# A change to a kernel

A Trainium2 kernel in raw Bass. Each change is traced through the code before it is run; then its result is given, and at the end why.

## The kernel

This version passes the check below. Parts that the changes do not touch are left out, as marked.

~~~python
from contextlib import ExitStack
import numpy as np
import concourse.bass as bass
from concourse import mybir
F32 = mybir.dt.float32
F32R = mybir.dt.float32r
BF16 = mybir.dt.bfloat16
I32 = mybir.dt.int32
U32 = mybir.dt.uint32
ALU = mybir.AluOpType
ACT = mybir.ActivationFunctionType
AX = mybir.AxisListType
P = 128
D = 512
# ... lines 15 to 18 left out
S = 256
T = B * S
NT = T // P
BT = S // P
class Count:
    def __init__(self, base=0, step=1):
        self.base, self.step, self.n = base, step, 0
    def inc(self, k=1):
        self.n += k
        return k * self.step
# ... lines 29 to 32 left out
    def __init__(self, filled, freed, items, before=0):
        assert items % len(filled) == 0 and before % len(filled) == 0
        self.before = before // len(filled)
        self.filled, self.freed, self.k, self.per = filled, freed, len(filled), items // len(filled)
# ... lines 37 to 49 left out
    def sem(name):
        taken.append(nc.alloc_semaphore(prefix + name))
        return taken[-1]
# ... lines 53 to 55 left out
def rsqrt_steps(eng, sem, c, v, y, a, h):
    eng.wait_ge(sem, c.now)
    eng.tensor_scalar(a.bitcast(I32), v.bitcast(I32), 1, None, ALU.arith_shift_right).then_inc(sem, c.inc())
    eng.tensor_scalar(h, v, -0.5, None, ALU.mult).then_inc(sem, c.inc())
    eng.wait_ge(sem, c.now)
    eng.tensor_scalar(y.bitcast(I32), a.bitcast(I32), -1.0, float(0x5F3759DF), ALU.mult, ALU.add).then_inc(sem, c.inc())
# ... lines 62 to 67 left out
        eng.scalar_tensor_tensor(out=y, in0=a, scalar=1.5, in1=y, op0=ALU.add, op1=ALU.mult).then_inc(sem, c.inc())
def layer_norm_scales(eng, sem, c, x, st, w, out, tiles=slice(0, NT)):
# ... lines 70 to 73 left out
def layer_norm_scalars(eng, sem, c, st, w, out, tiles=slice(0, NT)):
# ... lines 75 to 77 left out
    eng.tensor_tensor(w[1], st[:, :, 1], st[:, :, 4], ALU.subtract).then_inc(sem, c.inc())
    eng.tensor_tensor(w[2], st[:, :, 1], st[:, :, 4], ALU.add).then_inc(sem, c.inc())
    eng.wait_ge(sem, c.now)
    eng.scalar_tensor_tensor(out=w[1], in0=w[1], scalar=0.25, in1=w[1],
                             op0=ALU.mult, op1=ALU.mult).then_inc(sem, c.inc())
    eng.wait_ge(sem, c.now)
    eng.scalar_tensor_tensor(out=w[0], in0=w[0], scalar=1.0 / D, in1=w[1],
                             op0=ALU.mult, op1=ALU.add).then_inc(sem, c.inc())
# ... lines 86 to 90 left out
    eng.scalar_tensor_tensor(out=out[:, :, 1], in0=w[2], scalar=-0.5, in1=w[3],
                             op0=ALU.mult, op1=ALU.mult).then_inc(sem, c.inc())
# ... lines 93 to 98 left out
        self.I = wg.shape[2]
# ... lines 100 to 124 left out
def setup(nc, core, g_xattn, g_ffn):
    with ExitStack() as ctx:
        graw = ctx.enter_context(nc.sbuf_tensor("graw", [P, 4], F32))
        sem = semaphores(nc, ctx, "su_")
# ... lines 129 to 136 left out
        def _(eng):
            eng.memset(core.ident[:, :], 0.0).then_inc(zeroed, 1)
            eng.wait_ge(zeroed, 1)
            eng.affine_select(out=core.ident[:, :], in_=core.ident[:, :], compare_op=ALU.not_equal, fill=1.0,
                              base=0, pattern=[[-1, P]], channel_multiplier=1)
# ... lines 142 to 145 left out
def split_weights(nc, name, parts, raw, sync, vector, gpsimd, scalar=None):
    with ExitStack() as ctx:
        sem = semaphores(nc, ctx, name)
# ... lines 149 to 172 left out
        def _(eng):
            gpsimd[0](eng)
            for i in range(len(parts)):
                _, hi, lo, r = views(i)
                eng.wait_ge(hi_done, i + 1)
                eng.tensor_tensor(lo, r, r32(hi), ALU.subtract).then_inc(free, 1)
# ... lines 179 to 183 left out
def rope_tables(nc, ctx, pos, CS):
    HALF = 4
# ... lines 186 to 190 left out
    sb = lambda name, shape, dt=F32: ctx.enter_context(nc.sbuf_tensor(name, shape, dt))
# ... lines 192 to 195 left out
    sem = semaphores(nc, ctx, "rt_")
# ... lines 197 to 217 left out
        eng.scalar_tensor_tensor(out=A, in0=U, scalar=-HI, in1=A, op0=ALU.mult, op1=ALU.add).then_inc(vdone, c.inc())
        eng.wait_ge(vdone, c.now)
        eng.scalar_tensor_tensor(out=A, in0=U, scalar=-LO, in1=A, op0=ALU.mult, op1=ALU.add).then_inc(vdone, c.inc())
# ... lines 221 to 238 left out
def rope_attention(nc, core, ctx_d, pos, Wq, Wkv, Wout, bout, gate, add_column, columns_added, split):
    H, HD = 32, 16
    R = 2 * HD
    PAIRS = H // 2
    HALF = PAIRS // 2
# ... lines 244 to 286 left out
    with ExitStack() as ctx:
        sb = lambda name, shape, dt=F32: ctx.enter_context(nc.sbuf_tensor("a_" + name, shape, dt))
        sem = semaphores(nc, ctx, "a_")
        wq, wkv, wo = sb("wq", [P, KD, D]), sb("wkv", [P, KC, 2 * D]), sb("wo", [P, KD, D])
        CS = sb("cs", [P, NT, 2, 2 * 8])
        lnsc, llw = sb("lnsc", [P, NT, 2]), sb("llw", [P, 5, NT])
        brow, blow, bias = sb("brow", [1, D]), sb("blow", [1, D], F32R), sb("bias", [2, D], F32R)
        one, ones = sb("one", [2, P]), sb("ones", [2, P], F32R)
# ... lines 295 to 303 left out
        Pr = sb("P", [P, NP_, BT, S])
# ... lines 305 to 314 left out
        consts, vseq = sem("consts"), sem("vseq")
# ... lines 316 to 321 left out
        turned, pt_done = [sem(f"turned{j}") for j in range(2)], [sem(f"pt_done{j}") for j in range(2)]
# ... lines 323 to 330 left out
        X = core.X
# ... lines 332 to 339 left out
        def ge(eng, s_, n):
            if n > 0:
                eng.wait_ge(s_, n)
# ... lines 343 to 416 left out
        def _(eng):
# ... lines 418 to 437 left out
            def split_piece(i):
# ... lines 439 to 447 left out
                eng.tensor_tensor(raw[:, 0:k * m], raw[:, 0:k * m], r32(high[:, 0:k * m]),
                                  ALU.subtract).then_inc(plow_done, 1)
# ... lines 450 to 462 left out
        def _(eng):
# ... lines 464 to 466 left out
            eng.sem_inc(all_scales, 1)
# ... lines 468 to 476 left out
            eng.tensor_tensor(blow[:, :], brow[:, :], r32(bias[0:1, :]), ALU.subtract).then_inc(bias_set, 1)
            def top(g, j):
                eng.wait_ge(scored[j], g + 1)
                eng.tensor_reduce(nm[:, g % 4, j, :], SC[j][:, :].rearrange("p (t k) -> p t k", t=BT),
                                  AX.X, ALU.max, negate=True).then_inc(topped, 1)
# ... lines 482 to 486 left out
            def turned_back(g):
                eng.wait_ge(turned[0], g + 1)
                until_weighted(eng, g)
                eng.tensor_copy(PT[:, 2 * g % NPT, :, :].rearrange("p t s -> p (t s)"), T_[0][:, :]).then_inc(pt_done[0], 1)
            def rotate(b, n):
# ... lines 492 to 506 left out
                eng.sem_inc(*freed(it))
            def low_part(b, n):
                eng.wait_ge(hi_done, 4 * b + n + 1)
                eng.tensor_tensor(part(n, 1), as_part(rot[:, n % 2, :]), part(n, 0), ALU.subtract).then_inc(lo_done, 1)
# ... lines 511 to 556 left out
        def _(eng):
# ... lines 558 to 566 left out
            def turned_back(g):
                eng.wait_ge(turned[1], g + 1)
# ... lines 569 to 627 left out
        def _(eng):
# ... lines 629 to 681 left out
            def scores(g):
# ... lines 683 to 690 left out
                for t in range(BT):
                    for half, q in enumerate((qT, qS)):
                        for j in range(2):
# ... lines 694 to 696 left out
                            if t == BT - 1 and half == 1:
                                m.then_inc(scored[j], 1)
            def turn_exponentials(g):
                for j in (1, 0):
# ... lines 701 to 706 left out
                    m.then_inc(turned[j], 1)
            def weighted(n):
# ... lines 709 to 719 left out
                for k in range(BT):
                    for odd in range(2):
                        for j in range(4):
                            h = OH * o + 2 * j + odd
                            at = (h // 2) * VW + odd * HD
                            m = eng.matmul(O[32 * j:32 * (j + 1), 0:S], V[b % 2][:, k, at:at + 2 * HD],
                                           PT[:, (OH * n + 2 * j + odd) % NPT, k, :],
                                           start=(k == 0 and odd == 0), stop=(k == BT - 1 and odd == 1))
# ... lines 728 to 745 left out
def expert_ffn(nc, core, w_gate, split, gate, Wq, Wk, Wv, Wkv_dca, Wo):
    E, K, I = w_gate.shape[0], 4, split.I
    J = 3
    TAIL = I - 2 * P
    SHARED = 2
    BLOCK = P
    DENSE = SHARED * NT
    NR = (T * K + E * (BLOCK - 1)) // BLOCK
    NU = DENSE + NR
# ... lines 755 to 757 left out
    GATE, UP, DOWN = KD * GE, KD * I, J * D
    RAW = GATE + UP + DOWN
    NW = 3
# ... lines 761 to 768 stand in the diff
            eng.wait_ge(sem, n)
    xn_rows = nc.dram_tensor("b_xn_rows", [T + BLOCK, D], F32, kind="Internal").ap()
    y_rows = nc.dram_tensor("b_y_rows", [T + BLOCK, D], F32, kind="Internal").ap()
    core.xn_rows, core.y_rows = xn_rows, y_rows
    slots = nc.dram_tensor("b_slots", [PADS + BLOCK, 2], F32, kind="Internal").ap()
    with ExitStack() as ctx:
        sb = lambda n, shape, dt=F32: ctx.enter_context(nc.sbuf_tensor("b_" + n, shape, dt))
# ... lines 776 to 782 stand in the diff
        ysb = sb("ysb", [P, RING, D])
        entry = sb("entry", [P, NR, 2])
        lnsc, lw = sb("lnsc", [P, NT, 2]), sb("lw", [P, 5, NT])
# ... lines 786 to 788 left out
        m1, s1 = sb("m1", [P, GT]), sb("s1", [P, GT])
# ... lines 790 to 792 left out
        earlier, ones = sb("earlier", [P, P], BF16), sb("ones", [P, P], BF16)
        none = sb("none", [P, GT * E], BF16)
        region_i, region = sb("region_i", [P, E], I32), sb("region", [P, E])
        expert_i, expert = sb("expert_i", [P, E], I32), sb("expert", [P, E])
        at_step_i, at_step = sb("at_step_i", [P, 1], I32), sb("at_step", [P, 1])
        token = sb("token", [P, NT, K], I32)
        slot, sel = sb("slot", [P, GT, E]), sb("sel", [P, GT, E])
        at_k = sb("at_k", [P, GT, K])
        at_i, at_u = sb("at_i", [P, GT, K], I32), sb("at_u", [P, NT, K], U32)
        ent = sb("ent", [P, NT, K, 2])
# ... lines 803 to 810 stand in the diff
        G = [ctx.enter_context(nc.psum_tensor(f"b_G{i}", [P, 512], F32)) for i in range(2)]
        U = ctx.enter_context(nc.psum_tensor("b_U", [P, 512], F32))
        AT = ctx.enter_context(nc.psum_tensor("b_AT", [P, 512], F32))
# ... lines 814 to 820 stand in the diff
            sem(n) for n in ("cleared", "zero_set", "empty_set", "rows_cleared", "slots_cleared")]
        consts = sem("consts")
        xn_ready, turned, x_hi, x_lo = sem("xn_ready"), sem("turned"), sem("x_hi"), sem("x_lo")
        g_done, up_done, silu_done, act_done = sem("g_done"), sem("up_done"), sem("silu_done"), sem("act_done")
        a_turned, a_hi, a_lo, y_done, y_free = (sem("a_turned"), sem("a_hi"), sem("a_lo"), sem("y_done"), sem("y_free"))
        shifted, exped, mask_ready, counted, counts_used = [
            sem(n) for n in ("shifted", "exped", "mask_ready", "counted", "counts_used")]
# ... lines 828 to 834 stand in the diff
        block = ctx.enter_context(nc.Block())
        CONSTS = 8
# ... lines 837 to 846 left out
        def loaded(eng, s):
            eng.wait_ge(gate_in[s % NW], 32 * (s // NW + 1))
            eng.wait_ge(rest_in[s % NW], 64 * (s // NW + 1))
        def rows_of(t):
            return slice(t * P, (t + 1) * P)
        @block.sync
        def _(eng):
            def weights(s):
                if s == NW or s == NW + 1:
                    eng.wait_ge(y_done, (s - NW + 1) * NT)
                if s > NW + 1:
                    used = eng.value_load(end_i[0:1, s - NW - SHARED:s - NW - SHARED + 1], min_val=DENSE, max_val=NU)
                    eng.wait_ge(y_done, used)
                for i, w in enumerate((wh, wl)):
                    r, p_ = r32(w[:, s % NW, :]), split.parts[s, i]
                    eng.dma_start(r[:, 0:GATE].rearrange("p (k n) -> p k n", k=KD)[:, :, 0:I],
                                  p_[:, 0:KD * I].rearrange("p (k n) -> p k n", k=KD)).then_inc(gate_in[s % NW], 16)
                for i, w in enumerate((wh, wl)):
                    r, p_ = r32(w[:, s % NW, :]), split.parts[s, i]
                    eng.dma_start(r[:, GATE:GATE + UP + 2 * D],
                                  p_[:, KD * I:2 * KD * I + 2 * D]).then_inc(rest_in[s % NW], 16)
                    if s == 0:
                        eng.wait_ge(cleared, 2 * NW)
                    eng.dma_start(r[0:TAIL, GATE + UP + 2 * D:RAW],
                                  p_[0:TAIL, 2 * KD * I + 2 * D:]).then_inc(rest_in[s % NW], 16)
            def routed_ready(s):
                loaded(eng, s)
                eng.sem_inc(routed_in, 1)
            def next_weights(i):
                j = i % 2
                if i < 4:
                    w = Wq[i * P:(i + 1) * P, :]
                elif i < 8:
                    w = (Wk, Wv)[j][(i - 4) // 2 * P:((i - 4) // 2 + 1) * P, :]
                elif i < 12:
                    w = Wkv_dca[(i - 8) // 2 * P:((i - 8) // 2 + 1) * P, j * D:(j + 1) * D]
                else:
                    w = Wo[(i - 12) * P:(i - 11) * P, :]
                eng.dma_start(core.X[:, i, :], w).then_inc(next_in, 16)
            def entries(r):
                ge(eng, entry_in[r % ENT], 16 * (r // ENT))
                at = eng.value_load(plan_i[0:1, 2, r:r + 1], min_val=0, max_val=PADS)
                eng.dma_start(entry[:, r, :], slots[bass.ds(at, BLOCK), :]).then_inc(entry_in[r % ENT], 16)
# ... lines 890 to 892 left out
            eng.dma_start(xn_rows[T:T + BLOCK, :], zero[:, :]).then_inc(rows_cleared, 16)
# ... lines 894 to 896 left out
            for q in range(PADS // (P * BLOCK)):
                eng.dma_start(flat[q], empty[:, :, :].rearrange("p r c -> p (r c)")).then_inc(slots_cleared, 16)
# ... lines 899 to 914 stand in the diff
                    weights(NW)
                if u == ENTRIES:
                    routed_ready(SHARED)
                    eng.wait_ge(plan_known, 1)
                    eng.wait_ge(ent_sent, 16 * NT * K)
                if ENTRIES <= u < DENSE:
                    for r in range(EARLY * (u - ENTRIES), EARLY * (u - ENTRIES + 1)):
                        entries(r)
                t = u - NT
                if NT <= u <= DENSE and t % 4 == 0 and t:
                    eng.wait_ge(y_free, u)
                    eng.dma_start(y_rows[(t - 4) * P:t * P, :].rearrange("(t p) d -> p t d", p=P),
# ... lines 927 to 944 stand in the diff
                for w in (wh, wl):
                    eng.memset(r32(w[:, i, GATE + UP + 2 * D:RAW]), 0.0).then_inc(cleared, 1)
            eng.memset(zero[:, :], 0.0).then_inc(zero_set, 1)
            eng.memset(empty[:, :, 0:1], 0.0).then_inc(empty_set, 1)
            eng.iota(empty[:, :, 1:2].bitcast(I32), pattern=[[1, BLOCK], [0, 1]], base=T,
# ... lines 950 to 954 left out
            eng.iota(region_i[:, :], pattern=[[REGION, E]], base=0, channel_multiplier=0).then_inc(consts, 1)
            eng.iota(expert_i[:, :], pattern=[[1, E]], base=0, channel_multiplier=0).then_inc(consts, 1)
            eng.iota(at_step_i[:, :], pattern=[[1, 1]], base=0, channel_multiplier=1).then_inc(consts, 1)
            eng.iota(third_i[:, :], pattern=[[3, 6]], base=3, channel_multiplier=0).then_inc(consts, 1)
            eng.iota(token[:, :, :], pattern=[[P, NT], [0, K]], base=0, channel_multiplier=1).then_inc(consts, 1)
            eng.wait_ge(consts, CONSTS + 1)
            eng.affine_select(out=tri[:, :, :], in_=tri[:, :, :], compare_op=ALU.is_gt, fill=0.0, base=0,
                              pattern=[[1, E], [-1, E]], channel_multiplier=0).then_inc(consts, 1)
            eng.affine_select(out=earlier[:, :], in_=earlier[:, :], compare_op=ALU.is_gt, fill=0.0, base=0,
                              pattern=[[1, P]], channel_multiplier=-1).then_inc(consts, 1)
            eng.memset(act[:, :, :], 0.0).then_inc(consts, 1)
            def send_entries(g):
                eng.wait_ge(ent_ready, g + 1)
                for t in range(GT * g, GT * g + GT):
                    for k in range(K):
                        eng.indirect_dma_start(
                            out=slots, out_offset=bass.IndirectOffsetOnAxis(ap=at_u[:, t, k:k + 1], axis=0),
# ... lines 972 to 1016 stand in the diff
            def weights_at(v):
                r = v - DENSE
# ... lines 1019 to 1022 left out
                if r == 0:
                    eng.wait_ge(plan_known, 1)
                at_unit[v] = eng.value_load(plan_i[0:1, 0, r:r + 1], min_val=0, max_val=NW - 1)
                needed = eng.value_load(plan_i[0:1, 1, r:r + 1], min_val=1, max_val=E)
# ... lines 1027 to 1041 left out
            def up_products(v):
                if v < DENSE:
# ... lines 1044 to 1070 left out
            def count_chosen(g):
# ... lines 1072 to 1080 left out
                if g == NG - 1:
                    for t in range(NT):
                        m = eng.matmul(totals, ones[:, :], mask[:, t, :], start=(t == 0), stop=(t == NT - 1))
# ... lines 1084 to 1090 stand in the diff
            for k in range(KD):
                m = eng.transpose(R[:, k * E:(k + 1) * E], gw[:, k * P:(k + 1) * P], core.ident[0:E, 0:E])
            m.then_inc(gw_turned, 1)
            for u in range(-2, NU):
                if u + 2 < NU:
                    turn_tokens(u + 2)
                if 0 <= u + 1 < NU:
# ... lines 1098 to 1100 left out
                if 0 <= u + 1 < NU:
# ... lines 1102 to 1109 left out
        def _(eng):
            def copy_out(v):
                r = v - DENSE
# ... lines 1113 to 1119 stand in the diff
                ge(eng, up_done, v - 1)
                eng.activation(xh[:, v % 2].rearrange("p k n -> p (k n)"), XT[:, :], ACT.Copy).then_inc(x_hi, 1)
            def acts_high(v):
# ... lines 1123 to 1132 left out
            eng.activation(wh[:, 0, 0:GATE].rearrange("p (k n) -> p k n", k=KD)[:, :, I:GE],
                           R[:, 0:KD * E].rearrange("p (k n) -> p k n", k=KD), ACT.Copy).then_inc(gw_ready, 1)
            for u in range(-2, NU + 1):
                if u - 1 >= DENSE:
                    copy_out(u - 1)
                if u + 2 < NU:
                    tokens_high(u + 2)
                if 0 <= u < NU:
                    acts_high(u)
                if 0 <= u + 1 < NU:
                    gate_silu(u + 1)
                if u >= 4 and u % GT == 0 and u // GT <= NG:
                    g = u // GT - 1
                    pg = p[:, GT * g:GT * g + GT, :]
                    eng.wait_ge(shifted, g + 1)
# ... lines 1148 to 1164 stand in the diff
                pads = lambda w: w[:, 0, 0:GATE].rearrange("p (k n) -> p k n", k=KD)[:, :, I:GE]
                eng.tensor_tensor(pads(wl), R[:, 0:KD * E].rearrange("p (k n) -> p k n", k=KD), r32(pads(wh)),
                                  ALU.subtract).then_inc(gw_ready, 1)
            def tokens_low(v):
                eng.wait_ge(x_hi, v + 1)
                ge(eng, up_done, v - 1)
                eng.tensor_tensor(xl[:, v % 2].rearrange("p k n -> p (k n)"), XT[:, :],
                                  r32(xh[:, v % 2]).rearrange("p k n -> p (k n)"), ALU.subtract).then_inc(x_lo, 1)
            def acts_low(v):
                eng.wait_ge(a_hi, v + 1)
                ge(eng, y_done, v - 1)
                eng.tensor_tensor(al[:, v % 2, :], AT[:, 0:J * P], r32(ah[:, v % 2, :]), ALU.subtract).then_inc(a_lo, 1)
# ... lines 1177 to 1183 left out
            def acts(v):
# ... lines 1185 to 1188 left out
                if v < DENSE:
                    eng.tensor_tensor(a, U[:, 0:I], s_, ALU.mult).then_inc(act_done, 1)
                else:
                    r = v - DENSE
# ... lines 1193 to 1195 left out
            def shift_logits(g):
# ... lines 1197 to 1199 left out
                eng.tensor_reduce(m1[:, :], l_, AX.X, ALU.max).then_inc(vseq, c.inc())
                eng.wait_ge(vseq, c.now)
                eng.tensor_tensor(p_, l_, bc(m1[:, :]), ALU.subtract).then_inc(shifted, 1)
            def probabilities(g):
                p_ = p[:, GT * g:GT * g + GT, :]
                eng.wait_ge(exped, g + 1)
                eng.tensor_reduce(s1[:, :], p_, AX.X, ALU.add).then_inc(vseq, c.inc())
                eng.wait_ge(vseq, c.now)
                eng.reciprocal(m1[:, :], s1[:, :]).then_inc(vseq, c.inc())
# ... lines 1209 to 1212 left out
            def ranks(g):
# ... lines 1214 to 1216 left out
                eng.tensor_reduce(rank[:, :, :], gt[:, :, :, :], AX.X, ALU.add).then_inc(vseq, c.inc())
# ... lines 1218 to 1220 left out
            def places(g):
# ... lines 1222 to 1228 left out
                for k in range(K):
                    eng.scalar_tensor_tensor(out=sel[:, :, :], in0=rank[:, :, :], scalar=float(k), in1=slot[:, :, :],
                                             op0=ALU.is_equal, op1=ALU.mult).then_inc(vseq, c.inc())
                    eng.wait_ge(vseq, c.now)
                    eng.tensor_reduce(at_k[:, :, k], sel[:, :, :], AX.X, ALU.add).then_inc(vseq, c.inc())
                    eng.wait_ge(vseq, c.now)
                    eng.scalar_tensor_tensor(out=sel[:, :, :], in0=rank[:, :, :], scalar=float(k), in1=p[:, tiles, :],
                                             op0=ALU.is_equal, op1=ALU.mult).then_inc(vseq, c.inc())
                    eng.wait_ge(vseq, c.now)
                    eng.tensor_reduce(ent[:, tiles, k, 0], sel[:, :, :], AX.X, ALU.add).then_inc(vseq, c.inc())
                    eng.wait_ge(vseq, c.now)
                eng.tensor_copy(at_u[:, tiles, :], at_k[:, :, :]).then_inc(vseq, c.inc())
                eng.tensor_copy(ent[:, tiles, :, 1].bitcast(I32), token[:, tiles, :]).then_inc(vseq, c.inc())
                eng.tensor_scalar(ent[:, tiles, :, 0], ent[:, tiles, :, 0], gate, None, ALU.mult).then_inc(vseq, c.inc())
                eng.wait_ge(vseq, c.now)
                eng.sem_inc(counts_used, 1)
                eng.sem_inc(ent_ready, 1)
            def make_plan():
                eng.tensor_scalar(nb_i[:, :], nb_i[:, :], 7, None, ALU.arith_shift_right).then_inc(vseq, c.inc())
# ... lines 1248 to 1250 left out
                eng.tensor_tensor(nb_p[:, :, :], tri[:, :, :], nb[:, :].unsqueeze(1).to_broadcast([P, E, E]),
                                  ALU.mult).then_inc(vseq, c.inc())
                eng.wait_ge(vseq, c.now)
# ... lines 1254 to 1259 stand in the diff
                eng.tensor_scalar(inside[:, 1, :], end[:, :], at_step[:, 0:1], None, ALU.is_le).then_inc(vseq, c.inc())
                eng.scalar_tensor_tensor(out=t_e[:, :], in0=base[:, :], scalar=-float(BLOCK), in1=region[:, :],
                                         op0=ALU.mult, op1=ALU.add).then_inc(vseq, c.inc())
# ... lines 1263 to 1287 stand in the diff
                if i < 4:
                    w = core.X[:, i, :].rearrange("p (h e) -> p h e", h=h)
                elif i < 6:
# ... lines 1291 to 1295 left out
                eng.tensor_reduce(next_mean[:, :], w, AX.X, ALU.add).then_inc(vseq, c.inc())
# ... lines 1297 to 1299 left out
                eng.tensor_tensor(w, w, next_mean[:, :].unsqueeze(2).to_broadcast([P, h, D // h]),
                                  ALU.subtract).then_inc(vseq, c.inc())
                eng.wait_ge(vseq, c.now)
            layer_norm_scalars(eng, vseq, c, core.st, lw, lnsc)
# ... lines 1304 to 1307 left out
            eng.tensor_copy(at_step[:, :], at_step_i[:, :]).then_inc(vseq, c.inc())
            eng.tensor_copy(third[:, :], third_i[:, :]).then_inc(vseq, c.inc())
            eng.wait_ge(vseq, c.now)
            for v in range(RING - 2):
                normed(v)
            for u in range(-2, NU + 1):
                if u + 4 < NT:
                    normed(u + 4)
                if u + 2 < NU:
                    tokens_low(u + 2)
                if 0 <= u < NU:
                    acts_low(u)
                if 0 <= u - 1 < DENSE:
                    add_shared(u - 1)
                if 0 <= u + 1 < NU:
# ... lines 1323 to 1335 left out
                if CENTRE <= u < CENTRE + 8:
                    centre_next(u - CENTRE)
def normed_attention(nc, core, weights, ctx_d, bq, bk, bv, bkv_dca, qn_w, qn_b, kn_w, kn_b,
                     kn_dca_w, kn_dca_b, bo_d, gate):
    H, HD = 16, 32
    DCA = 16
    MAIN = S - DCA
    MT = MAIN - P
    R = 64
    PAIRS = H // 2
    HALF = PAIRS // 2
# ... lines 1347 to 1383 left out
    with ExitStack() as ctx:
        sb = lambda name, shape, dt=F32: ctx.enter_context(nc.sbuf_tensor("c_" + name, shape, dt))
        sem = semaphores(nc, ctx, "c_")
        wq, wo = weights[:, 0:4, :], weights[:, 12:16, :]
        wkv, wdc = [weights[:, i:i + 4, :].rearrange("p (k s) d -> p k (s d)", k=KC) for i in (4, 8)]
        lnsc, st, llw = sb("lnsc", [P, NT, 2]), sb("st", [P, NT, 6]), sb("llw", [P, 5, NT])
# ... lines 1390 to 1408 left out
        Pr = sb("P", [P, NP_, BT, S])
# ... lines 1410 to 1417 left out
        T = [ctx.enter_context(nc.psum_tensor(f"c_T{i}", [P, 512], F32)) for i in range(2)]
# ... lines 1419 to 1421 left out
        consts, vseq = sem("consts"), sem("vseq")
# ... lines 1423 to 1433 left out
        turned, pt_done = [sem(f"turned{j}") for j in range(2)], [sem(f"pt_done{j}") for j in range(2)]
# ... lines 1435 to 1437 left out
        X = core.Xa
# ... lines 1439 to 1446 left out
        def ge(eng, s_, n):
            if n > 0:
                eng.wait_ge(s_, n)
# ... lines 1450 to 1468 left out
        def _(eng):
# ... lines 1470 to 1476 left out
            def spread_out(b, n, i):
# ... lines 1478 to 1481 left out
                for j in range(2):
                    if n == "q":
                        for r in (0, R):
                            eng.dma_start(r32(q4[r:r + R, j, pairs, :]),
                                          r32(qT[R * j:R * (j + 1), :, :])).then_inc(copied["q"], 16)
# ... lines 1487 to 1534 left out
        def _(eng):
# ... lines 1536 to 1542 left out
            eng.affine_select(out=main_row[:, 1, :], in_=main_row[:, 1, :], compare_op=ALU.is_ge, fill=0.0,
                              base=MT - 1, pattern=[[-1, P]], channel_multiplier=0).then_inc(consts, 1)
# ... lines 1545 to 1600 left out
        def _(eng):
            c = Count()
            def centred(w, k, n, rows=P):
                m = mean[0:rows, 0:k * n]
                eng.wait_ge(vseq, c.now)
                eng.tensor_reduce(m.rearrange("p (k h) -> p k h", k=k), w, AX.X, ALU.add).then_inc(vseq, c.inc())
# ... lines 1607 to 1609 left out
                eng.tensor_tensor(w, w, m.rearrange("p (k h) -> p k h", k=k).unsqueeze(3).to_broadcast([rows, k, n, HD]),
                                  ALU.subtract).then_inc(vseq, c.inc())
# ... lines 1612 to 1617 left out
            eng.sem_inc(first_scales, 1)
            one = lambda i: core.ident[0:4, i:i + 1]
            eng.scalar_tensor_tensor(out=low_row[:, :], in0=one(1), scalar=-1.0, in1=one(3),
                                     op0=ALU.mult, op1=ALU.subtract).then_inc(vseq, c.inc())
# ... lines 1622 to 1639 left out
            eng.sem_inc(all_scales, 1)
# ... lines 1641 to 1651 left out
            def denominators(g):
# ... lines 1653 to 1655 left out
                eng.tensor_reduce(den[:, h:h + 2, :, 1], Pr[:, i:i + 2, :, MAIN:S], AX.X, ALU.add).then_inc(vseq, c.inc())
                eng.wait_ge(vseq, c.now)
                eng.reciprocal(rec[:, h:h + 2, :, :], den[:, h:h + 2, :, :]).then_inc(rec_done, 1)
            def turned_back(g):
                eng.wait_ge(turned[0], g + 1)
                ge(eng, weighted_done, (g - NPT // 2) // 2 + 1)
                eng.tensor_copy(PT[:, 2 * g % NPT, :, :].rearrange("p t s -> p (t s)"), T[0][:, :]).then_inc(pt_done[0], 1)
            def squares_summed(b, n):
# ... lines 1664 to 1666 left out
                eng.tensor_reduce(ss[:, n * H:(n + 1) * H], sq[:, n % 2, :].rearrange("p (h e) -> p h e", h=H),
                                  AX.X, ALU.add).then_inc(ss_done, 1)
            def over_spread(b):
# ... lines 1670 to 1675 left out
                eng.sem_inc(spread, 1)
            def low_part(b, n):
                eng.wait_ge(hi_done, 4 * b + n + 1)
                eng.tensor_tensor(part(n, 1), as_part(cen[:, n, :]), part(n, 0), ALU.subtract).then_inc(lo_done, 1)
# ... lines 1680 to 1698 left out
            for s in range(FIRST, LAST):
# ... lines 1700 to 1720 left out
                if s == SCALES:
# ... lines 1722 to 1724 left out
                    eng.sem_inc(all_scales, 1)
# ... lines 1726 to 1737 left out
        def _(eng):
# ... lines 1739 to 1752 left out
            def turned_back(g):
                eng.wait_ge(turned[1], g + 1)
# ... lines 1755 to 1782 left out
            def deviations(b, n):
# ... lines 1784 to 1789 left out
                eng.sem_inc(We[number[b, n] % NW_], 1)
# ... lines 1791 to 1831 left out
        def _(eng):
# ... lines 1833 to 1902 left out
            def turn_exponentials(g):
                eng.wait_ge(p_ready, g + 1)
                for j in (1, 0):
# ... lines 1906 to 1910 left out
                    m.then_inc(turned[j], 1)
# ... lines 1912 to 1940 left out
def add_column(eng, core, table, scattered, c):
    if c:
        eng.wait_ge(scattered, 16 * c)
    eng.indirect_dma_start(out=table, out_offset=bass.IndirectOffsetOnAxis(ap=core.place_rows[:, c:c + 1], axis=0),
                           in_=core.place_sums[:, c, :], in_offset=None, compute_op=ALU.add).then_inc(scattered, 16)
def scatter_tables(nc, core, x, W, atoms, eaw, importance, mask_idx, table):
# ... lines 1947 to 1951 left out
    NW = 512
    with ExitStack() as ctx:
        sb = lambda n, shape, dt=F32: ctx.enter_context(nc.sbuf_tensor("st_" + n, shape, dt))
        sem = semaphores(nc, ctx, "st_")
# ... lines 1956 to 1967 left out
        m1, s1 = sb("m1", [E, 1]), sb("s1", [E, 1])
# ... lines 1969 to 1975 left out
        HALF = C // 2
# ... lines 1977 to 1981 left out
        x_in = [sem(f"x_in{q}") for q in range(4)]
        consts, vseq, aseq, eq_ready, eqm_ready, parts_ready, tb_done, delta_done, delta_used, wT_done, summed = [
            sem(n) for n in ("consts", "vseq", "aseq", "eq_ready", "eqm_ready", "parts_ready", "tb_done", "delta_done",
                             "delta_used", "wT_done", "summed")]
# ... lines 1986 to 1988 left out
        def _(eng):
# ... lines 1990 to 1996 left out
            for q in range(4):
                eng.dma_start(core.X[:, 4 * q:4 * q + 4, :], xf[:, 4 * q:4 * q + 4, :]).then_inc(x_in[q], 16)
# ... lines 1999 to 2005 left out
            for q in range(4):
                eng.wait_ge(x_in[q], 16)
        @block.gpsimd
        def _(eng):
            eng.memset(zeros[:, :], 0.0).then_inc(consts, 1)
            eng.memset(ones[:, :], 1.0).then_inc(consts, 1)
            eng.iota(dump_i[:, :], pattern=[[1, C]], base=H * H, channel_multiplier=C).then_inc(consts, 1)
            for i in range(2):
                half = slice(i * HALF, (i + 1) * HALF)
# ... lines 2015 to 2018 left out
        def _(eng):
# ... lines 2020 to 2023 left out
            eng.activation(ea[:, :], ea[:, :], ACT.Exp, bias=m1[:, 0:1], accum_out=s1[:, 0:1]).then_inc(aseq, 1)
# ... lines 2025 to 2032 left out
        def _(eng):
            c = Count()
            eng.wait_ge(loaded, 16)
            eng.tensor_reduce(m1[:, :], ea[:, :], AX.X, ALU.max, negate=True).then_inc(vseq, c.inc())
            eng.wait_ge(aseq, 1)
            eng.reciprocal(m1[:, :], s1[:, :]).then_inc(vseq, c.inc())
# ... lines 2039 to 2042 left out
            for i in range(2):
                half = slice(i * HALF, (i + 1) * HALF)
# ... lines 2045 to 2047 left out
            eng.tensor_scalar(at_col[:, :], idx_i[:, :], H - 1, 9, ALU.bitwise_and,
                              ALU.logical_shift_left).then_inc(vseq, c.inc())
# ... lines 2050 to 2123 left out
def routed_maps(nc, core, gate_w, table, out):
    E, K = gate_w.shape[0], 2
    BLOCK = P
    NR = (T * K + E * (BLOCK - 1)) // BLOCK
# ... lines 2128 to 2132 left out
    XR, RING, ENT = 8, 6, 8
    AHEAD = 4
# ... lines 2135 to 2137 left out
    def ge(eng, sem, n):
        if n > 0:
            eng.wait_ge(sem, n)
    xn_rows = core.xn_rows
    y_rows = nc.dram_tensor("d_y_rows", [K * T + PADS + SPARE * BLOCK, D], F32, kind="Internal").ap()
    slots = nc.dram_tensor("d_slots", [PADS + SPARE * BLOCK, C], F32, kind="Internal").ap()
    with ExitStack() as ctx:
        sb = lambda n, shape, dt=F32: ctx.enter_context(nc.sbuf_tensor("d_" + n, shape, dt))
        sem = semaphores(nc, ctx, "d_")
        M, Me = sb("M", [P, 2, D, E]), sb("Me", [P, E, KD, D])
        lnsc, lw = sb("lnsc", [P, NT, 2]), sb("lw", [P, 5, NT])
        xn, xg = core.X[:, 0:XR, :], core.X[:, XR:XR + RING, :]
# ... lines 2150 to 2152 left out
        m1, s1 = sb("m1", [P, GT]), sb("s1", [P, GT])
# ... lines 2154 to 2156 left out
        before, s8 = sb("before", [P, NG, E], BF16), sb("s8", [P, E])
        earlier, ones = sb("earlier", [P, P], BF16), sb("ones", [P, P], BF16)
# ... lines 2159 to 2162 left out
        at_step_i, at_step = sb("at_step_i", [P, 1], I32), sb("at_step", [P, 1])
        slot, sel = sb("slot", [P, GT, E]), sb("sel", [P, GT, E])
# ... lines 2165 to 2167 left out
        nb_i, nb, base, end = (sb("nb_i", [P, E], I32), sb("nb", [P, E]), sb("base", [P, E]), sb("end", [P, E]))
        nb_p, inside, t_e = sb("nb_p", [P, E, E]), sb("inside", [P, 2, E]), sb("t_e", [P, E])
        plan = sb("plan", [P, 6])
        plan_i = sb("plan_i", [1, 2, 64], I32)
        entry = sb("entry", [P, NR, C])
        ysb = sb("ysb", [P, RING, D])
        XT = [ctx.enter_context(nc.psum_tensor(f"d_XT{i}", [P, KD * P], F32)) for i in range(2)]
        LGT = ctx.enter_context(nc.psum_tensor("d_LGT", [E, GT * P], F32))
        LG = [ctx.enter_context(nc.psum_tensor(f"d_LG{i}", [P, GT * E], F32)) for i in range(2)]
        R = ctx.enter_context(nc.psum_tensor("d_R", [P, 512], F32))
# ... lines 2178 to 2183 left out
        empty_set, slots_cleared, consts, vseq = [sem(n) for n in ("empty_set", "slots_cleared", "consts", "vseq")]
        xn_ready, turned, copied, lg_done, lg_copied, lg_turned = [
            sem(n) for n in ("xn_ready", "turned", "copied", "lg_done", "lg_copied", "lg_turned")]
        xn_kept = [sem(f"xn_kept{i}") for i in range(XR)]
# ... lines 2188 to 2191 left out
        plan_ready, plan_turned, plan_known = sem("plan_ready"), sem("plan_turned"), sem("plan_known")
        entry_in, x_got = [sem(f"entry_in{i}") for i in range(ENT)], [sem(f"x_got{i}") for i in range(RING)]
        rows_turned, rows_copied, y_done, y_scaled = [
            sem(n) for n in ("rows_turned", "rows_copied", "y_done", "y_scaled")]
        y_sent = [sem(f"y_sent{i}") for i in range(RING)]
# ... lines 2197 to 2204 left out
        def _(eng):
            def entries(r):
                ge(eng, entry_in[r % ENT], 16 * (r // ENT))
                at = eng.value_load(plan_i[0:1, 1, r:r + 1], min_val=0, max_val=PADS + (SPARE - 1) * BLOCK)
                eng.dma_start(entry[:, r, :], slots[bass.ds(at, BLOCK), :]).then_inc(entry_in[r % ENT], 16)
# ... lines 2210 to 2243 left out
        def _(eng):
# ... lines 2245 to 2273 left out
            def gather(r):
                ge(eng, rows_turned, r - RING + 1)
                eng.wait_ge(entry_in[r % ENT], 16 * (r // ENT + 1))
                eng.indirect_dma_start(
                    out=xg[:, r % RING, :], out_offset=None, in_=xn_rows,
                    in_offset=bass.IndirectOffsetOnAxis(ap=entry[:, r, 1:2].bitcast(U32), axis=0)
                ).then_inc(x_got[r % RING], 16)
# ... lines 2281 to 2568 left out
def program(nc, x, ctx_1024, fside_BxSx2_0, g_xattn, g_ffn, *args):
    attn0, ffn0, attn1, ffn1, out = args[0:4], args[4:11], args[11:27], args[27:33], args[33]
    gate_w, W, atoms, atom_weights, importance, mask_idx = ffn1
    core = Core()
    table = nc.dram_tensor("table", [D * D + mask_idx.shape[0], atom_weights.shape[0]], F32, kind="Internal").ap()
    with ExitStack() as ctx:
        core.X = ctx.enter_context(nc.sbuf_tensor("X", [P, NT, D], F32))
        core.ident = ctx.enter_context(nc.sbuf_tensor("ident", [P, P], F32))
        core.gates = ctx.enter_context(nc.sbuf_tensor("gates", [P, 4], F32))
        core.st = ctx.enter_context(nc.sbuf_tensor("st", [P, NT, 6], F32))
# ... lines 2579 to 2591 left out
        core.Xa = ctx.enter_context(nc.sbuf_tensor("Xa", [P, NT, D], F32))
# ... lines 2593 to 2613 left out
~~~

## The check

Each version is built for the chip and then run in the instruction-level simulator with its race detector on. The run must end, and the outputs must be finite and agree with the reference within bounds. A version can fail by a data race, a semaphore race, a deadlock, NaN or inf, wrong values, a read of memory that it has not written, or a refusal by the build. The simulator fills memory that was never written with NaN and refuses most reads of bytes that still belong to an earlier tile.

## Change 1, to the kernel above

~~~diff
--- before.py
+++ after.py
@@ -761,8 +761,9 @@
     GT = 4
     NG = NT // GT
     RING, ENT = 4, 8
-    NEXT, CENTRE = DENSE + 12, DENSE + 24
-    ENTRIES, EARLY = 24, 5
+    XR, AHEAD = 8, 6
+    CENTRE = DENSE + 48
+    ENTRIES, EARLY = 26, 4
     assert split.shared == SHARED and 0 < TAIL <= P and K == 4 and NR <= P
     def ge(eng, sem, n):
         if n > 0:
@@ -776,7 +777,7 @@
         sem = semaphores(nc, ctx, "b_")
         sems = lambda n, k=2: [sem(f"{n}{c}") for c in range(k)]
         wh, wl = sb("wh", [P, NW, RAW], F32R), sb("wl", [P, NW, RAW], F32R)
-        xg = sb("xg", [P, RING, D])
+        xg = sb("xg", [P, XR, D])
         xh, xl = sb("xh", [P, 2, KD, P], F32R), sb("xl", [P, 2, KD, P], F32R)
         silu, act = sb("silu", [P, 2, I]), sb("act", [P, 2, J * P])
         ah, al = sb("ah", [P, 2, J * P], F32R), sb("al", [P, 2, J * P], F32R)
@@ -803,8 +804,9 @@
         nb_i, nb, base, end = (sb("nb_i", [P, E], I32), sb("nb", [P, E]), sb("base", [P, E]), sb("end", [P, E]))
         nb_p, inside, t_e = sb("nb_p", [P, E, E]), sb("inside", [P, 2, E]), sb("t_e", [P, E])
         third_i, third, past = sb("third_i", [P, 6], I32), sb("third", [P, 6]), sb("past", [P, 6])
-        plan = sb("plan", [P, 4])
-        plan_i = sb("plan_i", [1, 3, P], I32)
+        odd_i, odd, prior_i = sb("odd_i", [P, 1], I32), sb("odd", [P, 1]), sb("prior_i", [P, 1], I32)
+        plan = sb("plan", [P, 6])
+        plan_i = sb("plan_i", [1, 4, P], I32)
         end_i = sb("end_i", [1, E], I32)
         XT = ctx.enter_context(nc.psum_tensor("b_XT", [P, 512], F32))
         R = ctx.enter_context(nc.psum_tensor("b_R", [P, 512], F32))
@@ -814,7 +816,7 @@
         Y = [ctx.enter_context(nc.psum_tensor(f"b_Y{i}", [P, 512], F32)) for i in range(2)]
         counts = R[:, 0:GT * E]
         totals = R[:, GT * E:GT * E + E]
-        xn_kept, x_in, x_got = sems("xn_kept", RING), sems("x_in", RING), sems("x_got", RING)
+        xn_kept, x_in, x_got = sems("xn_kept", XR), sems("x_in", XR), sems("x_got", XR)
         gate_in, rest_in, routed_in = sems("gate_in", NW), sems("rest_in", NW), sem("routed_in")
         gw_in, gw_turned, gw_ready = sem("gw_in"), sem("gw_turned"), sem("gw_ready")
         cleared, zero_set, empty_set, rows_cleared, slots_cleared = [
@@ -828,7 +830,7 @@
         ent_ready, ent_sent = sem("ent_ready"), sem("ent_sent")
         plan_ready, plan_turned, plan_known = sem("plan_ready"), sem("plan_turned"), sem("plan_known")
         entry_in = sems("entry_in", ENT)
-        x_sent, y_sent = sem("x_sent"), sem("y_sent")
+        x_sent, y_sent, others_added = sem("x_sent"), sems("y_sent"), sem("others_added")
         next_in = sem("next_in")
         next_mean = sb("next_mean", [P, 16])
         vseq = sem("vseq")
@@ -899,16 +901,16 @@
             eng.dma_start(slots[PADS:PADS + BLOCK, :].rearrange("(o r) c -> o (r c)", o=1),
                           empty[0:1, :, :].rearrange("p r c -> p (r c)")).then_inc(slots_cleared, 16)
             for u in range(-4, DENSE + 1):
-                v = u + 4
-                if v < NT:
+                if u + 4 < NT:
+                    v = u + 4
                     eng.wait_ge(xn_ready, v + 1)
-                    eng.dma_start(xn_rows[rows_of(v), :], xg[:, v % RING, :]).then_inc(xn_kept[v % RING], 16)
-                elif v < DENSE:
-                    t = v - NT
-                    eng.wait_ge(turned, v - RING + 1)
-                    eng.wait_ge(xn_kept[t % RING], 16 * (t // RING + 1))
-                    eng.wait_ge(xn_kept[t % RING], 16 * NT // RING)
-                    eng.dma_start(xg[:, v % RING, :], xn_rows[rows_of(t), :]).then_inc(x_in[v % RING], 16)
+                    eng.dma_start(xn_rows[rows_of(v), :], xg[:, v % XR, :]).then_inc(xn_kept[v % XR], 16)
+                if NT <= u + AHEAD < DENSE:
+                    v = u + AHEAD
+                    eng.wait_ge(turned, v - XR + 1)
+                    for i in {(v - NT) % XR, v % XR}:
+                        eng.wait_ge(xn_kept[i], 16 * NT // XR)
+                    eng.dma_start(xg[:, v % XR, :], xn_rows[rows_of(v - NT), :]).then_inc(x_in[v % XR], 16)
                 if u in (2, 8):
                     weights(1 if u == 2 else 2)
                 if u == NT + 2:
@@ -927,18 +929,23 @@
                                   core.X[:, t - 4:t, :]).then_inc(x_sent, 16)
             weights(NW + 1)
             routed_ready(NW)
-            for r in range(EARLY * (DENSE - ENTRIES), NR):
+            first, half = EARLY * (DENSE - ENTRIES), (EARLY * (DENSE - ENTRIES) + NR) // 2
+            for r in range(first, half):
                 entries(r)
             routed_ready(NW + 1)
+            for r in range(half, NR):
+                entries(r)
             eng.wait_ge(x_sent, 64)
-            for i in range(16):
-                next_weights(i)
             for s in range(NW + 2, split.sets):
                 weights(s)
                 routed_ready(s)
+                if s < NW + 4:
+                    for i in range(8 * (s - NW - 2), 8 * (s - NW - 1)):
+                        next_weights(i)
             eng.wait_ge(rows_cleared, 32)
             eng.wait_ge(next_in, 256)
-            eng.wait_ge(y_sent, 16 * NR)
+            for q in range(2):
+                eng.wait_ge(y_sent[q], 16 * ((NR + 1 - q) // 2))
         @block.gpsimd
         def _(eng):
             for i in range(NW):
@@ -972,45 +979,51 @@
                             in_=ent[:, t, k, :], in_offset=None).then_inc(ent_sent, 16)
             def gather(v):
                 r = v - DENSE
-                eng.wait_ge(turned, v - RING + 1)
+                eng.wait_ge(turned, v - XR + 1)
                 eng.wait_ge(entry_in[r % ENT], 16 * (r // ENT + 1))
                 eng.indirect_dma_start(
-                    out=xg[:, v % RING, :], out_offset=None, in_=xn_rows,
+                    out=xg[:, v % XR, :], out_offset=None, in_=xn_rows,
                     in_offset=bass.IndirectOffsetOnAxis(ap=entry[:, r, 1:2].bitcast(U32), axis=0)
-                ).then_inc(x_got[v % RING], 16)
+                ).then_inc(x_got[v % XR], 16)
             def add_rows(v):
                 r = v - DENSE
+                if r:
+                    prior = eng.value_load(plan_i[0:1, 3, r:r + 1], min_val=16, max_val=16 * NR)
+                    eng.wait_ge(y_sent[1 - r % 2], prior)
+                    eng.sem_inc(others_added, 1)
+                ge(eng, y_sent[r % 2], 16 * (r // 2))
                 eng.wait_ge(y_free, v + 1)
-                ge(eng, y_sent, 16 * r)
                 eng.indirect_dma_start(
                     out=y_rows, out_offset=bass.IndirectOffsetOnAxis(ap=entry[:, r, 1:2].bitcast(U32), axis=0),
-                    in_=ysb[:, v % RING, :], in_offset=None, compute_op=ALU.add).then_inc(y_sent, 16)
+                    in_=ysb[:, v % RING, :], in_offset=None, compute_op=ALU.add).then_inc(y_sent[r % 2], 16)
             eng.wait_ge(slots_cleared, 16 * (E * REGION // (P * BLOCK) + 1))
             for g in range(NG):
                 send_entries(g)
             eng.wait_ge(rows_cleared, 32)
-            for i in range(RING):
-                eng.wait_ge(xn_kept[i], 16 * NT // RING)
-            for u in range(DENSE - 4, NU + 1):
-                if u + 4 < NU:
-                    gather(u + 4)
+            for i in range(XR):
+                eng.wait_ge(xn_kept[i], 16 * NT // XR)
+            eng.wait_ge(plan_known, 1)
+            for u in range(DENSE - AHEAD, NU + 1):
+                if u + AHEAD < NU:
+                    gather(u + AHEAD)
                 if u - 1 >= DENSE:
                     if u - 1 == DENSE:
                         eng.wait_ge(x_sent, 64)
                     add_rows(u - 1)
-            eng.wait_ge(y_sent, 16 * NR)
+            for q in range(2):
+                eng.wait_ge(y_sent[q], 16 * ((NR + 1 - q) // 2))
         @block.tensor
         def _(eng):
             def turn_tokens(v):
                 if v < NT:
                     eng.wait_ge(xn_ready, v + 1)
                 elif v < DENSE:
-                    eng.wait_ge(x_in[v % RING], 16 * (v // RING - NT // RING + 1))
+                    eng.wait_ge(x_in[v % XR], 16 * (v // XR - NT // XR + 1))
                 else:
-                    eng.wait_ge(x_got[v % RING], 16 * (v // RING - DENSE // RING + 1))
+                    eng.wait_ge(x_got[v % XR], 16 * (v // XR - DENSE // XR + 1))
                 ge(eng, x_lo, v)
                 for k in range(KD):
-                    m = eng.transpose(XT[:, k * P:(k + 1) * P], xg[:, v % RING, k * P:(k + 1) * P],
+                    m = eng.transpose(XT[:, k * P:(k + 1) * P], xg[:, v % XR, k * P:(k + 1) * P],
                                       core.ident[:, :])
                 m.then_inc(turned, 1)
             at_unit = {}
@@ -1084,7 +1097,7 @@
                 m.then_inc(counted, 1)
             def turn_plan():
                 eng.wait_ge(plan_ready, 1)
-                for i in range(3):
+                for i in range(4):
                     m = eng.transpose(R[0:1, i * P:(i + 1) * P], plan[:, i:i + 1], core.ident[:, :])
                 m.then_inc(plan_turned, 1)
             eng.wait_ge(gw_in, 16)
@@ -1113,7 +1126,8 @@
                 if r == 0:
                     eng.wait_ge(y_free, DENSE)
                 eng.wait_ge(y_done, v + 1)
-                ge(eng, y_sent, 16 * (r - RING + 1))
+                if r >= RING:
+                    eng.wait_ge(y_sent[r % 2], 16 * ((r - RING) // 2 + 1))
                 eng.activation(ysb[:, v % RING, :], Y[v % 2][:, :], ACT.Copy).then_inc(y_free, 1)
             def tokens_high(v):
                 eng.wait_ge(turned, v + 1)
@@ -1148,17 +1162,17 @@
                     eng.activation(pg, pg, ACT.Exp).then_inc(exped, 1)
                 if u == 22:
                     eng.wait_ge(plan_turned, 1)
-                    eng.activation(plan_i[:, :, :].rearrange("o a n -> o (a n)"), R[0:1, 0:3 * P],
+                    eng.activation(plan_i[:, :, :].rearrange("o a n -> o (a n)"), R[0:1, 0:4 * P],
                                    ACT.Copy).then_inc(plan_known, 1)
         @block.vector
         def _(eng):
             c = Count()
             bc = lambda a: a.unsqueeze(2).to_broadcast([P, GT, E])
             def normed(v):
-                if v >= RING:
-                    eng.wait_ge(turned, v - RING + 1)
-                    eng.wait_ge(xn_kept[v % RING], 16 * (v // RING))
-                eng.tensor_scalar(xg[:, v % RING, :], core.X[:, v, :], lnsc[:, v, 0:1], lnsc[:, v, 1:2],
+                if v >= XR:
+                    eng.wait_ge(turned, v - XR + 1)
+                    eng.wait_ge(xn_kept[v % XR], 16 * (v // XR))
+                eng.tensor_scalar(xg[:, v % XR, :], core.X[:, v, :], lnsc[:, v, 0:1], lnsc[:, v, 1:2],
                                   ALU.mult, ALU.add).then_inc(xn_ready, 1)
             def router_low():
                 eng.wait_ge(gw_ready, 1)
@@ -1254,6 +1268,7 @@
                 eng.tensor_reduce(base[:, :], nb_p[:, :, :], AX.X, ALU.add).then_inc(vseq, c.inc())
                 eng.wait_ge(vseq, c.now)
                 eng.tensor_tensor(end[:, :], base[:, :], nb[:, :], ALU.add).then_inc(vseq, c.inc())
+                eng.tensor_scalar(odd_i[:, :], at_step_i[:, :], 1, None, ALU.bitwise_and).then_inc(vseq, c.inc())
                 eng.tensor_scalar(inside[:, 0, :], base[:, :], at_step[:, 0:1], None, ALU.is_le).then_inc(vseq, c.inc())
                 eng.wait_ge(vseq, c.now)
                 eng.tensor_scalar(end_i[:, :], end[0:1, :], float(DENSE), None, ALU.add).then_inc(vseq, c.inc())
@@ -1263,25 +1278,32 @@
                 eng.wait_ge(vseq, c.now)
                 eng.tensor_reduce(plan[:, 1:2], inside[:, 1, :], AX.X, ALU.add).then_inc(vseq, c.inc())
                 eng.tensor_tensor(inside[:, 0, :], inside[:, 0, :], inside[:, 1, :], ALU.subtract).then_inc(vseq, c.inc())
-                eng.wait_ge(vseq, c.now)
+                eng.tensor_copy(odd[:, :], odd_i[:, :]).then_inc(vseq, c.inc())
+                eng.wait_ge(vseq, c.now)
+                eng.tensor_tensor(sel[:, 0, :], inside[:, 0, :], base[:, :], ALU.mult).then_inc(vseq, c.inc())
                 eng.tensor_scalar(plan[:, 1:2], plan[:, 1:2], 1.0, float(E), ALU.add, ALU.min).then_inc(vseq, c.inc())
                 eng.tensor_tensor(t_e[:, :], inside[:, 0, :], t_e[:, :], ALU.mult).then_inc(vseq, c.inc())
                 eng.tensor_reduce(s1[:, 0:1], inside[:, 0, :], AX.X, ALU.add).then_inc(vseq, c.inc())
                 eng.tensor_scalar(plan[:, 3:4], at_step[:, 0:1], float(BLOCK), -float(PADS),
                                   ALU.mult, ALU.add).then_inc(vseq, c.inc())
                 eng.wait_ge(vseq, c.now)
+                eng.tensor_reduce(plan[:, 4:5], sel[:, 0, :], AX.X, ALU.add).then_inc(vseq, c.inc())
                 eng.tensor_scalar(past[:, :], third[:, :], plan[:, 1:2], 1.0, ALU.subtract,
                                   ALU.is_le).then_inc(vseq, c.inc())
                 eng.tensor_reduce(plan[:, 2:3], t_e[:, :], AX.X, ALU.add).then_inc(vseq, c.inc())
                 eng.tensor_tensor(s1[:, 0:1], s1[:, 0:1], plan[:, 3:4], ALU.mult).then_inc(vseq, c.inc())
                 eng.wait_ge(vseq, c.now)
+                eng.tensor_tensor(prior_i[:, :], plan[:, 4:5], odd[:, :], ALU.add).then_inc(vseq, c.inc())
                 eng.tensor_reduce(plan[:, 0:1], past[:, :], AX.X, ALU.add).then_inc(vseq, c.inc())
                 eng.tensor_tensor(plan[:, 2:3], plan[:, 2:3], s1[:, 0:1], ALU.add).then_inc(vseq, c.inc())
                 eng.wait_ge(vseq, c.now)
+                eng.tensor_scalar(prior_i[:, :], prior_i[:, :], 1, 4, ALU.arith_shift_right,
+                                  ALU.logical_shift_left).then_inc(vseq, c.inc())
                 eng.scalar_tensor_tensor(out=plan[:, 0:1], in0=plan[:, 0:1], scalar=-float(NW), in1=plan[:, 1:2],
                                          op0=ALU.mult, op1=ALU.add).then_inc(vseq, c.inc())
                 eng.tensor_scalar(plan[:, 2:3], plan[:, 2:3], float(PADS), None, ALU.add).then_inc(vseq, c.inc())
                 eng.wait_ge(vseq, c.now)
+                eng.tensor_scalar(plan[:, 3:4], prior_i[:, :], 16.0, None, ALU.max).then_inc(vseq, c.inc())
                 eng.tensor_scalar(plan[:, 0:1], plan[:, 0:1], 1.0, None, ALU.add).then_inc(plan_ready, 1)
             def centre_next(i):
                 h = 16
~~~

### Trace

1. Hunks in order.
 - Constants: `XR, AHEAD = 8, 6`; `NEXT` removed; `CENTRE` DENSE+48; `ENTRIES, EARLY = 26, 4`.
 - `xg` becomes [P, 8, 512]; `xn_kept`, `x_in`, `x_got` have 8 semaphores each.
 - New `odd_i`, `odd`, `prior_i`; `plan` six wide; `plan_i` four rows.
 - `y_sent` becomes a pair; `others_added` is new.
 - Sync: reloads 6 ahead, entries split, `next_weights` moved into the routed loop.
 - GpSimd: gathers 6 ahead; `add_rows` waits on a planned count.
 - PE: four plan transposes. ACT: `copy_out` wait and a 512-column plan copy. DVE: `normed` ring and the plan arithmetic.

2. Sizes. `x_sent` reaches 64 by four stores at t = 4, 8, 12, 16, so NT = 16 and DENSE = 32. E is not printed; NR is 64 + (127E)//128, and 79 for E = 16, used below as an example. `xg` grows 8 KiB per partition; the total cannot be formed because several allocations are left out.

3. Is a slot of `xg` reused too early in the dense part? `normed(8)` waits `turned` ≥ 1 and `xn_kept[0]` ≥ 16, so token tile 0 is both transposed and stored. `normed(15)` waits 8 and `xn_kept[7]` ≥ 16. The reload begins at u = 10, v = 16: `turned` ≥ 9 and `xn_kept[0]` ≥ 32. Tile 8's store was issued at u = 4 on the same queue, so the wait can be met. At u = 25, v = 31, `turned` ≥ 24 and `xn_kept[7]` ≥ 32, with tile 15 stored at u = 11. The set `{(v - NT) % XR, v % XR}` has one member because 16 % 8 = 0. PE waits `x_in[0]` ≥ 16 at v = 16 and ≥ 32 at v = 24. Each count matches its one load.

4. Gathers. u runs from 26. `gather(32)` waits `turned` ≥ 25 and `entry_in[0]` ≥ 16; PE expects `x_got[0]` ≥ 16·(4 − 4 + 1). A middle one, v = 60, waits `turned` ≥ 53, slot 4, and PE expects 16·(7 − 4 + 1) = 64 after v = 36, 44, 52, 60. The last, with NU = 111, is v = 110, `turned` ≥ 103. PE turns only two ahead, and GpSimd at u needs `turned` ≥ u − 1, which does not depend on `add_rows(u - 1)`. No cycle closes here.

5. Can sync stall? At u = 18 `weights(NW)` waits `y_done` ≥ 16, while reloads up to v = 23 are already issued; enough for unit 15. At u = 26 all reloads are issued, then `plan_known` and `ent_sent` are waited for; ACT produces the plan at u = 22, and tokens through 31 are available. Entries 0..23 go out for u = 26..31. After set 4's load is requested, `routed_ready(3)` and entries 24..50 follow, then `routed_ready(4)`, then 51..78. Set 4's load depends only on `y_done` ≥ 32, so the later entries are reached.

6. Is `next_weights` late for `centre_next` at u = 80? Sets 5 and 6 wait for `end_i[0]` and `end_i[1]`. An expert holds at most 2048 tokens, 16 blocks, so these ends are at most 48 and 64, before DVE needs u = 80. The writes into `core.X` still follow `eng.wait_ge(x_sent, 64)`. The exact waits in `centre_next` are left out. Whether a left-out line still uses `NEXT` cannot be seen.

7. Plan arithmetic. `sel[:, 0, :]` holds inside·base after a wait; `plan[:, 4:5]` sums it, giving the first block of the step's expert. `prior_i` = ((base + odd) >> 1) << 4. For r odd the other parity is even, and the even blocks below base number (base + 1)//2; for r even, the odd ones number base//2. The formula counts both rightly. Each dependent operation has `eng.wait_ge(vseq, c.now)` before it. `plan[:, 3:4]` is reused only after the product with `s1` has been waited for.

8. Does `plan_ready` cover the new `plan[:, 3:4]` write? It is carried by the next DVE instruction, with no wait between. The Trainium skill (PSUM page) calls VectorE's queue strict FIFO, and an engine-attached update fires on completion; in addition, the TensorE transposes of columns 0 to 2 come before that of column 3. A small suspicion remains, not a demonstrated fault. Four transposes fill R[0:1, 0:512], exactly the bank, and `plan_i` [1, 4, 128] matches it. GpSimd's `value_load` follows its new `eng.wait_ge(plan_known, 1)`.

9. `copy_out`: r = 4 waits `y_sent[0]` ≥ 16, block 0; r = 5 waits `y_sent[1]` ≥ 16, block 1; r = 78 waits `y_sent[0]` ≥ 16·38, block 74. So ysb slot r % 4 is free. Each parity waits for its own previous add, `ge(eng, y_sent[r % 2], 16 * (r // 2))`, so only one DMA is in flight per semaphore and no partial counts mix. The final waits are 16·40 and 16·39, the right totals for 79.

10. Which adds into `y_rows` are now unordered? Formerly `ge(eng, y_sent, 16 * r)` ordered every pair. Now r − 1 and r can overlap when they belong to one expert. A token appears once per expert, so real rows differ, and pads sit only in the expert's last block. Blocks of an earlier expert are covered by `prior`. Those pairs are sound.

11. What of steps past the last used block? There every `base` ≤ r and every `end` ≤ r, so `inside[:, 0, :]` becomes all zero. Then `plan[:, 2:3]` is 0 + PADS, and `entries` loads `slots[PADS:PADS + BLOCK]` for every such step, the same rows each time. These come from `empty`, whose iota has base T and one count per BLOCK position: targets are the dump rows from T onward.

12. The order for these steps: the sum of inside·base is 0, so `prior_i` is 0 for either parity, and the `max` makes it 16. Take E = 16 and 72 used blocks, so r = 72..78 are unused. r = 74 waits `y_sent[1]` ≥ 16, met long ago by block 1, and `y_sent[0]` ≥ 16·37, block 72. Nothing waits for block 73, which adds to the same dump rows. Does `y_free` close it? `copy_out(74)` waits `y_sent[0]` for block 70 only. `turned` concerns `xg`. `others_added` is never waited for in the printed lines. The pair stays unordered.

13. The first unused step also meets the last used block's pads on those rows, if that block has any. Does an unused step exist? NR assumes nearly every expert has the worst remainder, so ordinary routing leaves some. `add_rows` runs for all v below NU with no skip.

14. Is the overlap harmless? The added weights there are zero, so output values survive. The Trainium skill (DMA page) says that an accumulate reads its destination and writes later with nothing holding the bytes, and that one queue does not order two DMAs. That makes it a genuine unordered access in DRAM. `send_entries` issues many unordered indirect writes to distinct rows and passes, so whole-table treatment is unlikely; a detector that follows actual rows would report this pair.

15. Weighing: rings, counts and plan formula hold. The one open fault is the unused blocks' accumulates into dump rows, with `prior` fixed at 16. It does not change finite results and cannot hang, so failure depends on the race detector following indirect rows. Next in rank comes the `plan_ready` coverage. The forecast is a data race, with considerable room for a pass.

Verdict before the run: it fails with a data race (chance of passing: 45 in 100).

### Result

The version failed with a data race.

~~~text
RaceCondition: Single-core race (core 0)
READ(b_y_rows) without proper synchronization with prior op WRITE(b_y_rows) that updates b_y_sent1 to 576, but this READ only waited on b_y_sent1 >= 560. Both are SDMA packets (numbered per (queue, engine) ring, over the whole run, in the order their producers registered them): prior is packet #246 on SWDGE queue 0 (qPoolDynamic) engine 0; current is packet #247 on SWDGE queue 0 (qPoolDynamic) engine 0: same ring (engine 0), but no packet from #246 up to (not including) #247 carries DMB, and a bit on the later packet itself orders nothing before it. Remedy: DMB on the earlier packet (or one be [cut]
Prior Instruction I-13989 :  PL DMACopy out=[dt.float32@b_y_rows_set:[[512, 2176], [1, 512]]] in=[dt.float32@b_ysb_set+1536:[[2048, 128], [1, 512]], dt.uint32@b_entry_set+143:[[158, 128], [1, 1]], R[Pool_last_index_13987]] queue=qPoolDynamic mode=Copy oob_is_err=True cce_op=AluOpType.add single_packet=False ant_dge_precooked=False  update:S[b_y_sent1]+=16
Current Instruction I-14005 :  PL DMACopy out=[dt.float32@b_y_rows_set:[[512, 2176], [1, 512]]] in=[dt.float32@b_ysb_set:[[2048, 128], [1, 512]], dt.uint32@b_entry_set+145:[[158, 128], [1, 1]], R[Pool_last_index_14003]] queue=qPoolDynamic mode=Copy oob_is_err=True cce_op=AluOpType.add single_packet=False ant_dge_precooked=False  update:S[b_y_sent0]+=16
~~~

## Trying a fix

Steps 12 and 13 found it: `b_entry_set+143` is r = 71, `+145` is r = 72. Add 71 brings `b_y_sent1` to 576; r = 72 takes `prior` 16 and keeps only the earlier 560. Unused steps need base replaced by r, so that every earlier add is awaited.

~~~diff
--- before.py
+++ after.py
@@ -1281,5 +1281,6 @@
                 eng.tensor_copy(odd[:, :], odd_i[:, :]).then_inc(vseq, c.inc())
                 eng.wait_ge(vseq, c.now)
-                eng.tensor_tensor(sel[:, 0, :], inside[:, 0, :], base[:, :], ALU.mult).then_inc(vseq, c.inc())
+                eng.scalar_tensor_tensor(out=sel[:, 0, :], in0=base[:, :], scalar=at_step[:, 0:1], in1=inside[:, 0, :],
+                                         op0=ALU.subtract, op1=ALU.mult).then_inc(vseq, c.inc())
                 eng.tensor_scalar(plan[:, 1:2], plan[:, 1:2], 1.0, float(E), ALU.add, ALU.min).then_inc(vseq, c.inc())
                 eng.tensor_tensor(t_e[:, :], inside[:, 0, :], t_e[:, :], ALU.mult).then_inc(vseq, c.inc())
@@ -1294,5 +1295,6 @@
                 eng.tensor_tensor(s1[:, 0:1], s1[:, 0:1], plan[:, 3:4], ALU.mult).then_inc(vseq, c.inc())
                 eng.wait_ge(vseq, c.now)
-                eng.tensor_tensor(prior_i[:, :], plan[:, 4:5], odd[:, :], ALU.add).then_inc(vseq, c.inc())
+                eng.scalar_tensor_tensor(out=prior_i[:, :], in0=plan[:, 4:5], scalar=at_step[:, 0:1], in1=odd[:, :],
+                                         op0=ALU.add, op1=ALU.add).then_inc(vseq, c.inc())
                 eng.tensor_reduce(plan[:, 0:1], past[:, :], AX.X, ALU.add).then_inc(vseq, c.inc())
                 eng.tensor_tensor(plan[:, 2:3], plan[:, 2:3], s1[:, 0:1], ALU.add).then_inc(vseq, c.inc())
~~~

A used step still gets base − r + r; an unused one gets r, so r = 72 waits for 576 and r = 73 for 16·37 on the other parity. Same-parity waits cover the rest. The largest `prior` is 16·39, within 16·NR, and counts only adds already issued, so no wait can hang. Instruction and `vseq` counts are unchanged. The risks are the build refusing the pointer scalar and a later fault that this race hid. Chance of passing: 88 in 100.

The patched version passed the check.

The run confirms that with base replaced by r in `prior` on the unused steps the race is gone and nothing else fails; the patched version was not run on a chip. The two hunks form one formula and were tested together, so neither is proven alone. The patch cures the fault. It gives up only the overlap of unused steps with each other and with the block before them. Used steps keep the overlap that the change set out to gain.

## Why change 1 failed

The deciding rule, from the message and the DMA page of the Trainium skill, is that one ring does not order a read or a write after an earlier DMA's write and that an accumulate can lose another's write. Before the change `ge(eng, y_sent, 16 * r)` made each add wait for all earlier ones, unused steps included. On a chip the loss would fall on dump rows, outside the T token rows, so the checker alone objects as far as printed lines show (not run).

The trace in hindsight. Steps 11 to 13 decided it. Step 12's example of 72 used blocks fits the message, though the count was assumed. The patched version changes `prior` on unused steps alone and passes, so the later block was an unused step; likely it was the first, after a last used block with pads.

Step 5 is one short in "reloads up to v = 23 are already issued": at u = 18 the reload of v = u + 6 = 24 also precedes `weights(NW)` in the loop body. Its conclusion stands.

Step 14's doubt is settled: the detector follows actual indirect rows. The patched version still lets blocks of one expert overlap, and passes.

Step 8's doubt about `plan_ready` was not reported, and the patched version keeps that order. Step 6 rested partly on left-out `centre_next` waits.

To carry over. When a full chain of waits between accumulating DMAs is replaced by a computed count, evaluate that count for the padding steps too, where the selecting mask is all zero, and check which rows those steps write.
